# A change to a kernel

A Trainium2 kernel in raw Bass. Each change is traced through the code before it is run; then its result is given, and at the end why.

## The inputs

From the reference program:

~~~python
kernel_name = 'mk_gnn_preln_d4_gnn_r8_87c4cf'
~~~

The reference program's inputs, by name, type and shape:

~~~text
x: float32 [6250, 128]
src: int32 [206250]
dst: int32 [206250]
edge_attr_128: float32 [206250, 128]
edge_attr_2: float32 [206250, 2]
edge_weight: float32 [206250]
L1_gnn_mW1: float32 [258, 128]
L1_gnn_mb1: float32 [128]
L1_gnn_mW2: float32 [128, 128]
L1_gnn_mb2: float32 [128]
L1_gnn_uW1: float32 [256, 128]
L1_gnn_ub1: float32 [128]
L1_gnn_uW2: float32 [128, 128]
L1_gnn_ub2: float32 [128]
L1_gnn_gamma: float32 [128]
L1_gnn_beta: float32 [128]
L2_gnn_weight: float32 [128, 128]
L2_gnn_bias: float32 [128]
L3_gnn_W1: float32 [3, 128, 128]
L3_gnn_b1: float32 [3, 128]
L3_gnn_g1: float32 [3, 128]
L3_gnn_be1: float32 [3, 128]
L3_gnn_W2: float32 [3, 128, 128]
L3_gnn_b2: float32 [3, 128]
L3_gnn_g2: float32 [3, 128]
L3_gnn_be2: float32 [3, 128]
~~~

## The kernel

This version passes the check below. Parts that the changes do not touch are left out, as marked.

~~~python
from contextlib import ExitStack
import concourse.bass as bass
from concourse import mybir
FP32 = mybir.dt.float32
I32 = mybir.dt.int32
ALU = mybir.AluOpType
ACT = mybir.ActivationFunctionType
ENG = mybir.EngineType
NODES = 6250
EDGES = 206250
F = 128
P = 128
BLOCKS = -(-NODES // P)
# ... lines 14 to 17 left out
SG = -(-STEPS // P)
# ... lines 19 to 30 left out
LAYERS = 3
CHUNK = 4
CHUNKS = BLOCKS // CHUNK
C1 = CHUNKS + 1
WN = 2
WCOLS = WN * BLOCKS
# ... lines 37 to 43 left out
NP = BLOCKS * P
# ... lines 45 to 47 left out
def build_gnn(nc, x, src, dst, weight, attr128, attr2T, mW1, mb1, mW2, mb2, uW1, ub1, uW2, ub2, gamma, beta,
              W2g, bias2g, L3W1T, L3b1, L3g1, L3be1, L3W2T, L3b2, L3g2, L3be2, out):
    ctx = ExitStack()
    with ctx:
        def sb(name, shape, dt=FP32):
            return ctx.enter_context(nc.sbuf_tensor(name, shape, dt))
        def sem(name):
            return ctx.enter_context(nc.semaphore(name))
# ... lines 56 to 67 left out
        H = sb("H", [P, BLOCKS, F])
        ACC = sb("ACC", [P, BLOCKS, 2 * F + 1])
        T1 = sb("T1", [P, BLOCKS, F])
        BIG = sb("BIG", [P, 2 * NP])
        HT = BIG[:, 0:NP]
# ... lines 73 to 93 left out
        WR = ACCf[:, WG * (P + RUN):WG * (2 * P + RUN)]
        LOF = BIG[:, 0:WG * P]
        CODEF = BIG[:, WG * P:2 * WG * P]
# ... lines 97 to 100 left out
        OA = BIG[:, NP:NP + RING * QW * P].rearrange("p (s c) -> p s c", c=P)
        OR = T1f[:, WINDOWS:WINDOWS + RING * QW * 2 * WCOLS].rearrange("p (s c) -> p s c", c=2 * WCOLS)
        assert WINDOWS + RING * QW * 2 * WCOLS <= NP and NP + RING * QW * P <= 2 * NP - WINDOWS
        WB = [ACCf[:, k * NP:(k + 1) * NP] for k in range(2)]
        CB = [HT.bitcast(BF16)[:, k * NP:(k + 1) * NP] for k in range(2)]
# ... lines 106 to 111 stand in the diff
        ones = sb("ones", [P, P])
        epsc = sb("epsc", [P, 1])
        mW1s = sb("mW1s", [P, 2 * F])
# ... lines 115 to 119 left out
        lw1 = sb("lw1", [P, F])
        lw2 = sb("lw2", [P, F])
        bc = {}
# ... lines 123 to 125 left out
        g1c = sb("g1c", [P, 1])
        be1c = sb("be1c", [P, 1])
        b1r = sb("b1r", [1, F])
        b2r = sb("b2r", [1, F])
# ... lines 130 to 151 left out
        ST = sb("ST", [P, BLOCKS, 6])
        MV = sb("MV", [P, BLOCKS, 2])
        rstd = sb("rstd", [P, BLOCKS])
# ... lines 155 to 163 left out
        PS = [ctx.enter_context(nc.psum_tensor(f"ps{k}", [P, 512], FP32)) for k in range(8)]
        waits_passed = sem("waits_passed")
        fill_ready, consts, ident_zero = sem("fill_ready"), sem("consts"), sem("ident_zero")
        x_in, weights_in, layer_in = sem("x_in"), sem("weights_in"), sem("layer_weights_in")
# ... lines 168 to 175 left out
        pass_done = sem("pass_done")
# ... lines 177 to 180 left out
        hT_ps, hT_sb = sem("hT_in_psum"), sem("hT_in_sbuf")
        p_ps, p_sb, q_sb = sem("pq_in_psum"), sem("p_in_sbuf"), sem("q_in_sbuf")
        s_ready, sT_ps, sT_sb = sem("mean_hidden_ready"), sem("mean_hiddenT_in_psum"), sem("mean_hiddenT_in_sbuf")
# ... lines 184 to 192 stand in the diff
        wcode_ready, wturned, wcopied = sem("window_rows_ready"), sem("window_rows_turned"), sem("window_table_copied")
        over_ready, over_ps, flag_ready, flag_out = sem("overfull_ready"), sem("overfull_in_psum"), sem("flag_ready"), sem("flag_stored")
        hot_ready, hotw_ready = sem("window_onehots_ready"), sem("window_weighted_ready")
        group_ps, group_out = sem("group_in_psum"), sem("group_copied")
# ... lines 197 to 203 stand in the diff
        parts_ready = sem("h_parts_ready")
        general_sum, general_slots, general_hot, general_staged, general_init = (
            sem("general_sum_ready"), sem("general_slots_free"), sem("general_onehot_ready"), sem("general_indices_staged"), sem("general_pad"))
        general_out = sem("general_table_stored")
# ... lines 208 to 214 stand in the diff
                body(i * 2 + 1, CHUNK, 1)
            body(CHUNKS, 1, 0)
        def chunks_of_pe(body):
            for c in range(C1):
                body(c, CHUNK if c < CHUNKS else 1, c % 2)
        def pipeline(eng, lag, values, position):
# ... lines 221 to 223 left out
            with eng.Fori(1, BODIES) as i:
# ... lines 225 to 231 left out
        def wait_alone(eng, signal, value):
            eng.wait_ge(signal, value)
            eng.sem_inc(waits_passed, 1)
        def node_store(eng, dram, array, signal):
            eng.dma_start(dram[0:(BLOCKS - 1) * P, :].rearrange("(b p) f -> p b f", p=P),
                          array[:, 0:BLOCKS - 1, :]).then_inc(signal, 16)
            eng.dma_start(dram[(BLOCKS - 1) * P:NODES, :], array[0:LAST, BLOCKS - 1, :]).then_inc(signal, 16)
        def registers(engine, row, i, top, lag=0, n=U):
            _, values = nc.values_load_multi_w_load_instructions(
# ... lines 241 to 243 left out
        def blk(array, c, nb):
            return array[:, bass.ds(c * CHUNK, nb), :]
        def cols(array, c, nb):
            return array[:, bass.ds(c * CHUNK * P, nb * P)]
        def bank(pair, par, nb):
            return PS[pair + par][:, 0:nb * P]
        def bank3(pair, par, nb):
            return bank(pair, par, nb).rearrange("p (b f) -> p b f", f=F)
        def block_pairs(eng, body):
            with eng.Fori(0, BLOCKS // 2) as i:
# ... lines 254 to 259 stand in the diff
        def two_ways(eng, overfull, dense, general):
            with eng.If(overfull == 0):
                dense()
            with eng.Else():
                general()
# ... lines 265 to 270 left out
        def _(sp):
# ... lines 272 to 315 left out
            overfull = flag_of(ENG.SP, sp)
# ... lines 317 to 320 left out
            block_pairs(sp, store_block)
            sp.wait_ge(mat_out[0], 32 * 25)
            sp.wait_ge(mat_out[1], 32 * 24)
            def load_weights(base):
                def body(b, par, i):
                    sp.wait_ge(wsum_ps, base * BLOCKS + b + 1)
                    sp.dma_start(WIN[par], weight_mat[b, :, :]).then_inc(wblk_in[par], 16)
# ... lines 328 to 337 stand in the diff
            sp.wait_ge(h_ready, C1)
            two_ways(sp, overfull, lambda: load_weights(0), lambda: general_table(H, h_ready, C1))
            sp.wait_ge(p_sb, C1 + 1)
# ... lines 341 to 343 left out
            with sp.Fori(0, BODIES) as i:
                first = registers(ENG.SP, start_row, i, EDGES - P)
                for u in range(U):
                    k = u % SLOTS
                    sp.wait_ge(slots_free, i * U + (u + 1))
                    sp.dma_start(HE[:, k, F:2 * F], attr128[bass.ds(first[u], P), :]).then_inc(attr_in[k], 16)
                    sp.dma_start(A2[:, k, :], attr2T[:, bass.ds(first[u], P)]).then_inc(attr_in[k], 16)
            sp.wait_ge(sup_sb, C1 + 1)
# ... lines 352 to 358 stand in the diff
                               (bc["be2"][:, :], L3be2[bass.ds(l, 1), :].broadcast_to([P, F])),
                               (g1c[:, :], L3g1[bass.ds(l * F, F), :]), (be1c[:, :], L3be1[bass.ds(l * F, F), :])):
# ... lines 361 to 367 stand in the diff
        @block.gpsimd
        def _(pool):
            pool.memset(fill[:, :], FAR).then_inc(fill_ready, 1)
            pool.iota(iotai[:, :], pattern=[[1, P]], base=0, channel_multiplier=0).then_inc(fill_ready, 1)
            pool.memset(ones[:, :], 1.0).then_inc(fill_ready, 1)
            pool.iota(sveci[:, :], pattern=[[P, SG]], base=0, channel_multiplier=1).then_inc(consts, 1)
            pool.memset(ident[:, :], 0.0).then_inc(ident_zero, 1)
            pool.wait_ge(ident_zero, 1)
            pool.affine_select(out=ident[:, :], in_=ident[:, :], compare_op=ALU.not_equal, fill=1.0, base=0,
                               pattern=[[-1, P]], channel_multiplier=1).then_inc(consts, 1)
            pool.memset(epsc[:, :], EPS).then_inc(consts, 1)
            pool.memset(SRC[:, TROWS:TROWS + U], 0).then_inc(consts, 1)
            pool.iota(w2i[:, :], pattern=[[WN * P, WG]], base=0, channel_multiplier=WN).then_inc(consts, 1)
# ... lines 381 to 387 left out
            for g in range(WG):
                pool.indirect_dma_start(TD[:, g * P:(g + 1) * P], None, dst_rows, bass.IndirectOffsetOnAxis(ap=twi[:, g:g + 1], axis=0)).then_inc(td_in, 16)
            pool.wait_ge(wstart_ready, 1)
            for g in range(WG):
                for rows, to, n in ((src_rows, SR, P), (dst_rows, DR, RUN), (w_rows, WR, P)):
                    pool.indirect_dma_start(to[:, g * n:(g + 1) * n], None, rows.rearrange("t (c a) -> (t c) a", a=1),
                                            bass.IndirectOffsetOnAxis(ap=wstart[:, g:g + 1], axis=0)).then_inc(wrows_in, 16)
            pool.sem_inc(slots_free, SLOTS)
            pool.sem_inc(general_slots, SLOTS)
            pool.wait_ge(wcopied, WCOPIES)
            def weighted(b, par, i):
                pool.tensor_copy(WS[:, par, :], WW[:, bass.ds(b * WPB, WPB)]).then_inc(ws_ready, 1)
# ... lines 400 to 423 left out
            def general(at):
                wait_alone(pool, general_out, (at + 1) * 32)
                gathers(tables[0], at, general_staged, general_slots, general_gathered)
            nothing = lambda: pool.sem_inc(waits_passed, 1)
            overfull = flag_of(ENG.Pool, pool)
# ... lines 429 to 435 left out
        def _(act):
            for s in copied:
                if s not in (q_sb, agg_sb, o_sb, sup_sb):
                    act.sem_inc(s, 1)
            def stds(n):
                act.wait_ge(aggr_done, n * 6)
                act.activation(rstd[:, :], MV[:, :, 1], ACT.Sqrt, bias=epsc[:, 0:1]).then_inc(std_ready, 1)
            def relu_norm(n):
                act.wait_ge(norm_ready, n)
                def body(c, nb, par):
                    for j in range(nb):
                        b = c * CHUNK + j
                        last = act.activation(H[:, b, :], X[:, b, :], ACT.Relu, bias=nmr[:, bass.ds(b, 1)], scale=rstd[:, bass.ds(b, 1)])
                    last.then_inc(h_ready, 1)
                chunks(act, body)
            def copy_out(ready, done, to, pair, func=ACT.Copy, base=0, as_blocks=False, **kw):
                def body(c, nb, par):
                    act.wait_ge(ready, base + c + 1)
                    if as_blocks:
                        act.activation(blk(to, c, nb), bank3(pair, par, nb), func, **kw).then_inc(done, 1)
                    else:
                        act.activation(cols(to, c, nb), bank(pair, par, nb), func, **kw).then_inc(done, 1)
                chunks(act, body)
            act.wait_ge(consts, 5)
            stds(1)
            relu_norm(1)
            for k in range(3 * SG):
                act.wait_ge(turned, k + 1)
                act.activation((SRC, REL, WT)[k % 3][:, k // 3 * P:(k // 3 + 1) * P], PS[k % 4][:, 0:P], ACT.Copy).then_inc(turn_copied, 1)
            for k in range(WCOPIES):
                which, n = k % 3, min(4 * P, WINDOWS - k // 3 * 4 * P)
                act.wait_ge(wturned, k + 1)
# ... lines 468 to 474 stand in the diff
                    act.wait_ge(group_ps, b * GROUPS + q + 1 + RING)
                    for pair, to in ((q % 4, CB[par]), (4 + q % 4, WB[par])):
                        last = act.activation(
                            to.rearrange("p (h d) -> p h d", d=P)[:, :, q * QW * WN:(q + 1) * QW * WN].rearrange("p h (w j) -> p h w j", j=WN),
                            PS[pair][:, 0:QW * WCOLS].rearrange("p (w h j) -> p h w j", w=QW, j=WN), ACT.Copy)
                    last.then_inc(group_out, 1)
            act.wait_ge(flag_out, 16)
            block_pairs(act, group_copies)
            stds(2)
            relu_norm(2)
            copy_out(hT_ps, hT_sb, HT, 0)
            copy_out(p_ps, p_sb, T2n, 2, as_blocks=True)
            act.wait_ge(table_out, 32)
            overfull = flag_of(ENG.Activation, act)
            def act_step(i, u, _, on):
                if on(LAG_T):
                    v = (u - LAG_T) % U
                    act.wait_ge(dt_ps, i * U + (u - LAG_T + 1))
                    act.activation(DT[:, v % 2, :], PS[v % 2][:, 0:P], ACT.Copy).then_inc(dt_sb, 1)
# ... lines 494 to 500 left out
            copy_out(u_ps, u_sb, T2, 6, func=ACT.Relu, bias=ub1c[:, 0:1])
            stds(3)
            stds(4)
            relu_norm(4)
            copy_out(hT_ps, hT_sb, HT, 0, base=C1)
            stds(5)
            relu_norm(5)
            def parts(l):
                def first(c, nb, par):
                    act.activation(HP[:, bass.ds(c * CHUNK, nb), 0, :], blk(H, c, nb), ACT.Copy).then_inc(part1, 1)
                def second(c, nb, par):
# ... lines 512 to 533 stand in the diff
            pe.wait_ge(fill_ready, 3)
            for g in range(SG):
                pe.wait_ge(cmp_ready, g + 1)
                mm = pe.matmul(PS[7][:, 0:BLOCKS - 1], ones[:, :], cmp[:, g, :], start=(g == 0), stop=(g == SG - 1))
            mm.then_inc(tau_ready, 1)
            for k in range(3 * SG):
# ... lines 540 to 542 left out
                pe.transpose(PS[k % 4][:, 0:P], (SRCF, RELF, RW)[k % 3][:, k // 3, :], ident[:, :]).then_inc(turned, 1)
            for k in range(WCOPIES):
# ... lines 545 to 548 left out
                for g in range(k // 3 * 4, min(k // 3 * 4 + 4, WG)):
                    mm = pe.transpose(PS[k % 4][:, g % 4 * P:(g % 4 + 1) * P], (LOF, CODEF, WR)[k % 3][:, g * P:(g + 1) * P], ident[:, :])
                mm.then_inc(wturned, 1)
            pe.wait_ge(over_ready, 2)
            pe.matmul(PS[7][0:1, 0:WG], ones[:, 0:1], over[:, :], start=True, stop=True).then_inc(over_ps, 1)
            pe.wait_ge(flag_out, 16)
            pe.wait_ge(wcopied, WCOPIES)
            pe.sem_inc(group_ps, RING)
            def windows(b, par, i):
                for q in range(GROUPS):
# ... lines 559 to 561 left out
                    for j in range(QW):
                        k = q % RING * QW + j
                        pe.matmul(PS[q % 4][:, j * WCOLS:(j + 1) * WCOLS], OA[:, k, :], OR[:, k, 0:WCOLS], start=True, stop=True)
                        mm = pe.matmul(PS[4 + q % 4][:, j * WCOLS:(j + 1) * WCOLS], OA[:, k, :], OR[:, k, WCOLS:2 * WCOLS], start=True, stop=True)
                    mm.then_inc(group_ps, 1)
            block_pairs(pe, windows)
            pe.wait_ge(group_out, BLOCKS * GROUPS + 4)
            overfull = flag_of(ENG.PE, pe)
            def weight_products(base, array):
                def body(b, par, i):
                    pe.wait_ge(wblk_in[par], (i + 1) * 16 + base * 16 * (BLOCKS // 2 + 1 - par))
                    pe.wait_ge(wsum_used, base * BLOCKS + b + 1)
                    for h in range(BLOCKS):
# ... lines 575 to 590 stand in the diff
                        pe.wait_ge(general_gathered[u % SLOTS], (at * BODIES + i) * 32 + 16 * (u // SLOTS + 1))
                        pe.wait_ge(general_hot, at * STEPS + (i * U + u + 1))
                        pe.matmul(PS[4 + u % 4][:, 0:F], D[:, u % 4, :], G[:, u % SLOTS, :], start=True, stop=True).then_inc(general_sum, 1)
            def turn(ready, offset, ps, sb_, array, pair, base=0):
                def body(c, nb, par):
                    pe.wait_ge(ready, c + offset)
                    pe.wait_ge(sb_, base + c)
                    for j in range(nb):
                        mm = pe.transpose(PS[pair + par][:, j * P:(j + 1) * P], array[:, c * CHUNK + j, :], ident[:, :])
                    mm.then_inc(ps, 1)
                chunks_of_pe(body)
            def times(ready, offset, ps, sb_, arrayT, weights, pair, base=0, bias=None):
                def body(c, nb, par):
                    pe.wait_ge(ready, c + offset)
                    pe.wait_ge(sb_, base + c)
                    for j in range(nb):
                        to = PS[pair + par][:, j * P:(j + 1) * P]
                        if bias is not None:
                            pe.matmul(to, ones[0:1, :], bias, start=True, stop=False)
                        mm = pe.matmul(to, arrayT[:, bass.ds((c * CHUNK + j) * P, P)], weights, start=bias is None, stop=True)
                    mm.then_inc(ps, 1)
# ... lines 612 to 618 stand in the diff
            def pq(c, nb, par):
                pe.wait_ge(hT_sb, c + 2)
                pe.wait_ge(p_sb, c)
                pe.wait_ge(q_sb, c)
                for j in range(nb):
                    lhs = HT[:, bass.ds((c * CHUNK + j) * P, P)]
                    pe.matmul(PS[2 + par][:, j * P:(j + 1) * P], lhs, mW1s[:, 0:F], start=True, stop=True)
                    mm = pe.matmul(PS[4 + par][:, j * P:(j + 1) * P], lhs, mW1s[:, F:2 * F], start=True, stop=True)
                mm.then_inc(p_ps, 1)
            chunks_of_pe(pq)
            pe.wait_ge(regs_in, 96)
            pe.wait_ge(q_sb, C1 + 1)
            def pe_step(i, u, b, on):
                if on(LAG_T):
                    v = (u - LAG_T) % U
                    pe.wait_ge(onehot_ready, i * U + (u - LAG_T + 1))
                    pe.transpose(PS[v % 2][:, 0:P], D[:, v % DSLOTS, :], ident[:, :]).then_inc(dt_ps, 1)
                if on(LAG_PRE):
# ... lines 637 to 642 left out
                    pe.matmul(PS[2 + v % 2][:, 0:F], A2[:, v % SLOTS, :], mWcs[:, :], start=False, stop=True).then_inc(pre_ps, 1)
                if on(LAG_SUM):
                    v = (u - LAG_SUM) % U
                    pe.wait_ge(relu_done, i * U + (u - LAG_SUM + 1))
                    pe.matmul(PS[4 + v % 4][:, 0:2 * F + 1], D[:, v % DSLOTS, :], HE[:, v % SLOTS, :], start=True, stop=True).then_inc(sum_ready, 1)
# ... lines 648 to 650 left out
            turn(agg_sb, 2, aT_ps, aT_sb, ACC[:, :, 0:F], 4)
            def update(c, nb, par):
                pe.wait_ge(aT_sb, c + 2)
                pe.wait_ge(u_sb, c)
                pe.matmul(bank(6, par, nb), uW1s[:, 0, :], cols(HT, c, nb), start=True, stop=False)
                pe.matmul(bank(6, par, nb), uW1s[:, 1, :], cols(T2, c, nb), start=False, stop=True).then_inc(u_ps, 1)
            chunks_of_pe(update)
            times(u_sb, 2, o_ps, o_sb, T2, uW2s[:, :], 0)
            turn(h_ready, 2 * C1 + 1, hT_ps, hT_sb, H, 0, base=C1)
            times(hT_sb, C1 + 2, sup_ps, sup_sb, HT, Wgs[:, :], 2)
# ... lines 661 to 672 stand in the diff
            def link(ins):
                ins.then_inc(link_done, 1)
                links[0] += 1
                dve.wait_ge(link_done, links[0])
            for s in (q_sb, agg_sb, o_sb, sup_sb):
                dve.sem_inc(s, 1)
            def per_block(body):
                with dve.Fori(0, BLOCKS // 7) as i:
                    for j in range(7):
                        body(i * 7 + j)
            def statistics(array, n, wait=None):
                if wait is None:
                    per_block(lambda b: dve.bn_stats(ST[:, b, :], array[:, b, :]).then_inc(stats_done, 1))
                wait_alone(dve, stats_done, n * BLOCKS)
                steps = (lambda: dve.tensor_tensor(MV[:, :, 0], ST[:, :, 1], ST[:, :, 4], ALU.add),
                         lambda: dve.tensor_tensor(MV[:, :, 1], ST[:, :, 1], ST[:, :, 4], ALU.subtract),
                         lambda: dve.tensor_tensor(ST[:, :, 2], ST[:, :, 2], ST[:, :, 5], ALU.add),
                         lambda: dve.scalar_tensor_tensor(MV[:, :, 1], MV[:, :, 1], 0.25, MV[:, :, 1], ALU.mult, ALU.mult),
                         lambda: dve.tensor_scalar(MV[:, :, 0], MV[:, :, 0], 0.5, None, ALU.mult),
                         lambda: dve.scalar_tensor_tensor(MV[:, :, 1], ST[:, :, 2], 1.0 / F, MV[:, :, 1], ALU.mult, ALU.add))
                for k, step in enumerate(steps):
                    step().then_inc(aggr_done, 1)
                    dve.wait_ge(aggr_done, (n - 1) * len(steps) + (k + 1))
            def rstds(n):
                dve.wait_ge(std_ready, n)
                dve.reciprocal(rstd[:, :], rstd[:, :]).then_inc(part_done, 1)
                dve.wait_ge(part_done, n)
                dve.scalar_tensor_tensor(nmr[:, :], MV[:, :, 0], -1.0, rstd[:, :], ALU.mult, ALU.mult).then_inc(norm_ready, 1)
            link(dve.memset(X[:, BLOCKS - 1, :], 0.0))
            dve.sem_inc(acc_ready, 1)
# ... lines 703 to 757 left out
            dve.sem_inc(over_ready, 1)
# ... lines 759 to 763 left out
            dve.sem_inc(wcode_ready, 3)
# ... lines 765 to 768 left out
            def onehots(b, par, i):
                for q in range(GROUPS):
                    dve.wait_ge(group_ps, b * GROUPS + q + 1)
                    for j in range(QW):
                        k, w = q % RING * QW + j, bass.ds(b * WPB + q * QW + j, 1)
# ... lines 774 to 776 left out
            block_pairs(dve, onehots)
            dve.wait_ge(group_ps, BLOCKS * GROUPS + RING)
            overfull = flag_of(ENG.DVE, dve)
            def weight_sums(base, array):
                def body(b, par, i):
                    dve.wait_ge(wsum_ps, base * BLOCKS + b + 3)
# ... lines 783 to 789 stand in the diff
                def rest2(c, nb, par):
                    dve.wait_ge(part3, l * C1 + c + 1)
                    dve.tensor_tensor(HP[:, bass.ds(c * CHUNK, nb), 2, :], ACC[:, bass.ds(c * CHUNK, nb), 0:F], HP[:, bass.ds(c * CHUNK, nb), 1, :],
# ... lines 793 to 806 stand in the diff
                                         ALU.is_equal, ALU.mult if weighted else ALU.bypass).then_inc(signal, 1)
            def accumulate(i, u, at, to, width, sums, slots):
                dve.wait_ge(sums, at * STEPS + (i * U + u + 1))
                dve.wait_ge(slots, at * STEPS + (i * U + u + SLOTS))
                dve.tensor_tensor(to, to, PS[4 + u % 4][:, 0:width], ALU.add).then_inc(slots, 1)
            def pass_sums(at, array, weighted):
                with dve.Fori(0, BODIES) as i:
                    b = registers(ENG.DVE, blk_row, i, BLOCKS - 1)
                    for u in range(U + 2):
                        if u < U:
                            onehot(i, u, weighted)
                        if u >= 2:
                            accumulate(i, u - 2, at, array[:, b[u - 2], :], F, general_sum, general_slots)
                wait_alone(dve, general_slots, (at + 1) * STEPS + SLOTS)
# ... lines 821 to 824 left out
            def q_out(c, nb, par):
# ... lines 826 to 828 left out
                last.then_inc(q_sb, 1)
# ... lines 830 to 833 left out
            dve.sem_inc(acc_ready, 1)
            def dve_step(i, u, b, on):
                if on(0):
                    onehot(i, u, False, DSLOTS, onehot_ready)
                if on(LAG_PRE):
# ... lines 839 to 841 left out
                    dve.tensor_tensor(HE[:, v % SLOTS, 0:F], PS[2 + v % 2][:, 0:F], G[:, v % SLOTS, :], ALU.add).then_inc(hid_ready, 1)
# ... lines 843 to 862 left out
            wide = lambda n, nb: bc[n][:, :].rearrange("p (a f) -> p a f", a=1).broadcast_to([P, nb, F])
# ... lines 864 to 874 left out
            def normed(n, to, signal, base):
                wait_alone(dve, norm_ready, n)
                def body(c, nb, par):
                    for j in range(nb):
                        b = c * CHUNK + j
                        last = dve.tensor_scalar(to[:, b, :], to[:, b, :], MV[:, b, 0:1], rstd[:, bass.ds(b, 1)], ALU.subtract, ALU.mult)
                    last.then_inc(signal, 1)
                chunks(dve, body)
            def times_plus(array, scale, shift, plus, signal_a, a0, signal_b):
                def one(c, nb, par):
                    dve.tensor_tensor(blk(array, c, nb), blk(array, c, nb), wide(scale, nb), ALU.mult).then_inc(signal_a, 1)
                def two(c, nb, par):
                    dve.wait_ge(signal_a, a0 + c + 1)
                    dve.tensor_tensor(blk(array, c, nb), blk(array, c, nb), wide(shift, nb) if plus is None else blk(plus, c, nb),
                                      ALU.add).then_inc(signal_b, 1)
                chunks(dve, one)
                chunks(dve, two)
# ... lines 892 to 894 left out
            def add_to_x(c, nb, par):
                dve.wait_ge(o_sb, c + C1 + 2)
                dve.tensor_tensor(blk(X, c, nb), blk(X, c, nb), blk(T1, c, nb), ALU.add).then_inc(s_ready, 1)
# ... lines 898 to 901 left out
            def support_out(c, nb, par):
                dve.wait_ge(sup_ps, c + 1)
                dve.tensor_copy(blk(T1, c, nb), bank3(2, par, nb)).then_inc(sup_sb, 1)
            chunks(dve, support_out)
            def bias_init(c, nb, par):
                dve.tensor_copy(blk(H, c, nb), wide("bias2g", nb)).then_inc(s_ready, 1)
            dve.wait_ge(hT_sb, 2 * C1 + 1)
            chunks(dve, bias_init)
            dve.wait_ge(s_ready, 6 * C1)
            two_ways(dve, overfull, lambda: weight_sums(1, H), lambda: pass_sums(1, H, True))
            def relu_to_x(c, nb, par):
                dve.scalar_tensor_tensor(blk(X, c, nb), blk(H, c, nb), 0.0, blk(X, c, nb), ALU.max, ALU.add).then_inc(s_ready, 1)
            chunks(dve, relu_to_x)
            dve.wait_ge(s_ready, 7 * C1)
            statistics(X, 5)
# ... lines 917 to 945 stand in the diff
            dve.wait_ge(s_ready, 8 * C1)
            dve.sem_inc(out_ready, 1)
_INS = ["x", "src", "dst", "edge_weight", "edge_attr_128", "edge_attr_2", "L1_gnn_mW1", "L1_gnn_mb1", "L1_gnn_mW2", "L1_gnn_mb2",
# ... lines 949 to 970 left out
~~~

## The check

Each version is built for the chip and then run in the instruction-level simulator with its race detector on. The run must end, and the outputs must be finite and agree with the reference within bounds. A version can fail by a data race, a semaphore race, a deadlock, NaN or inf, wrong values, a read of memory that it has not written, or a refusal by the build. The simulator fills memory that was never written with NaN and refuses most reads of bytes that still belong to an earlier tile. The race detector takes semaphore waits and drains, with what follows from them, as order. Queue order serves between TensorE's matmuls and transposes, except in the row-tile case below; on another engine it does not order a compute instruction's write after an earlier compute instruction's read, whatever the distance. It also counts as data races, when nothing orders them, two engines on one PSUM bank and 32-partition quadrant, reads included; two matmuls from different row tiles of one tiling mode into one bank and quadrant; and two Pool instructions in which different Q7 cores both read or both write the same 16 partitions, the cores being counted from each operand's start partition. A wait on an engine's compute instruction covers its earlier compute instructions. Most reads of SBUF or PSUM bytes last written under another tensor's name are refused, padding included.

## Change 1, to the kernel above

~~~diff
--- before.py
+++ after.py
@@ -106,6 +106,7 @@
         WIN = [BIG[:, k * NP:(k + 1) * NP] for k in range(2)]
         HP = BIG[:, 0:3 * NP // 2].bitcast(BF16).rearrange("p (b k f) -> p b k f", k=3, f=F)
         CIN = [BIG[:, 3 * NP // 2:2 * NP].bitcast(BF16), REL_WT[:, 0:NP // 2].bitcast(BF16)]
+        NB_O, NB_OT, NB_Z, NB_ZT, NB_Y, NB_S = ([ACC[:, 2 * k + par, 0:F] for par in range(2)] for k in range(6))
         ident = sb("ident", [P, P])
         iota = sb("iota", [P, P])
         iotai = T1[:, 1, :].bitcast(I32)
@@ -184,9 +185,12 @@
         agg_ps, agg_sb, aT_ps, aT_sb = sem("agg_in_psum"), sem("agg_in_sbuf"), sem("aggT_in_psum"), sem("aggT_in_sbuf")
         u_ps, u_sb, o_ps, o_sb = sem("updT_in_psum"), sem("updT_in_sbuf"), sem("upd_in_psum"), sem("upd_in_sbuf")
         sup_ps, sup_sb = sem("support_in_psum"), sem("support_in_sbuf")
-        oT_ps, oT_sb, z_ps, z_sb = sem("outT_in_psum"), sem("outT_in_sbuf"), sem("z_in_psum"), sem("z_in_sbuf")
+        oT_ps, oT_sb, z_ps = sem("outT_in_psum"), sem("outT_in_sbuf"), sem("z_in_psum")
+        z_stats, z_aggr, z_std, z_rstd = sem("z_stats_ready"), sem("z_mean_var_ready"), sem("z_std_ready"), sem("z_rstd_ready")
+        y_stats, y_aggr, y_std, y_rstd = sem("y_stats_ready"), sem("y_mean_var_ready"), sem("y_std_ready"), sem("y_rstd_ready")
         zn_ready, zT_ps, zT_sb = sem("z_normed"), sem("zT_in_psum"), sem("zT_in_sbuf")
-        y_ps, y_sb, yn_ready, gelu_done = sem("y_in_psum"), sem("y_in_sbuf"), sem("y_normed"), sem("layer_out_ready")
+        y_ps, y_normed, y_scaled, yn_ready = sem("y_in_psum"), sem("y_normed"), sem("y_scaled"), sem("y_plus_h_ready")
+        h_shifted, gelu_done = sem("h_shifted"), sem("layer_out_ready")
         layer_used, out_ready, out_stored = sem("layer_weights_used"), sem("out_ready"), sem("out_stored")
         dlast_out, dlb_in = sem("dlast_stored"), sem("dlast_rows_in")
         tw_ready, td_in, wstart_ready, wrows_in = sem("window_tile_ready"), sem("window_tile_in"), sem("window_start_ready"), sem("window_rows_in")
@@ -197,7 +201,7 @@
         mat_out = [sem(f"matrix_block_stored{k}") for k in range(2)]
         wblk_in = [sem(f"weight_block_in{k}") for k in range(2)]
         cblk_in = [sem(f"count_block_in{k}") for k in range(2)]
-        wsum_ps, wsum_used, csum_ps, csum_used = sem("dense_sum_ready"), sem("dense_sum_used"), sem("count_sum_ready"), sem("count_sum_used")
+        wsum_ps, wsum_used, csum_ps, osum_ready = sem("dense_sum_ready"), sem("dense_sum_used"), sem("count_sum_ready"), sem("out_sum_ready")
         ws_ready = sem("block_weights_staged")
         csum_part = sem("count_sum_part_added")
         part1, part2, part3 = sem("h_part1_ready"), sem("h_rest1_ready"), sem("h_part2_ready")
@@ -208,7 +212,7 @@
         general_gathered = [sem(f"general_gathered{k}") for k in range(SLOTS)]
         gathered = [sem(f"gathered{k}") for k in range(SLOTS)]
         attr_in = [sem(f"attr_in{k}") for k in range(SLOTS)]
-        copied = (hT_sb, p_sb, q_sb, sT_sb, agg_sb, aT_sb, u_sb, o_sb, sup_sb, oT_sb, z_sb, zT_sb, y_sb)
+        copied = (hT_sb, p_sb, q_sb, sT_sb, agg_sb, aT_sb, u_sb, o_sb, sup_sb)
         def chunks(eng, body):
             with eng.Fori(0, CHUNKS // 2) as i:
                 body(i * 2, CHUNK, 0)
@@ -254,6 +258,22 @@
                 body(i * 2, 0, i)
                 body(i * 2 + 1, 1, i)
             body(BLOCKS - 1, 0, BLOCKS // 2)
+        def staggered(eng, stages):
+            head = -(-max(lag for lag, _ in stages) // 2) + 1
+            def apart(b):
+                for lag, body in stages:
+                    if 0 <= b - lag < BLOCKS:
+                        body(b - lag, (b - lag) % 2, (b - lag) // 2)
+            for b in range(2 * head):
+                apart(b)
+            with eng.Fori(head, BLOCKS // 2) as i:
+                for u in range(2):
+                    for lag, body in stages:
+                        body(i * 2 + (u - lag), (u - lag) % 2, i + (u - lag) // 2)
+            for b in range(BLOCKS - 1, BLOCKS + max(lag for lag, _ in stages)):
+                apart(b)
+        def again(v):
+            return not isinstance(v, int) or v >= 2
         def flag_of(engine, eng):
             eng.wait_ge(flag_out, 16)
             return nc.values_load(flag_tab[0:1, 0:1], engines=[engine], min_val=0, max_val=P * WG)
@@ -328,10 +348,16 @@
                 block_pairs(sp, body)
             def load_counts(l):
                 sp.wait_ge(wsum_used, 2 * BLOCKS + 2)
-                def body(b, par, i):
-                    sp.wait_ge(csum_ps, l * BLOCKS + b + 1)
+                def body(b, par, _):
+                    if again(b):
+                        sp.wait_ge(csum_ps, l * BLOCKS + (b - 1))
                     sp.dma_start(CIN[par], count_mat[b, :, :]).then_inc(cblk_in[par], 16)
-                block_pairs(sp, body)
+                body(0, 0, 0)
+                body(1, 1, 0)
+                with sp.Fori(1, BLOCKS // 2) as i:
+                    body(i * 2, 0, i)
+                    body(i * 2 + 1, 1, i)
+                body(BLOCKS - 1, 0, BLOCKS // 2)
             def general_table(array, signal, count):
                 wait_alone(sp, signal, count)
                 node_store(sp, tables[0], array, general_out)
@@ -352,7 +378,7 @@
             two_ways(sp, overfull, lambda: load_weights(1), lambda: general_table(T1, sup_sb, C1 + 1))
             with sp.Fori(0, LAYERS) as l:
                 wait_alone(sp, layer_used, l)
-                wait_alone(sp, gelu_done, l * C1)
+                wait_alone(sp, gelu_done, l * BLOCKS)
                 for to, of in ((lw1[:, :], L3W1T[bass.ds(l * F, F), :]), (lw2[:, :], L3W2T[bass.ds(l * F, F), :]),
                                (b1r[:, :], L3b1[bass.ds(l, 1), :]), (b2r[:, :], L3b2[bass.ds(l, 1), :]),
                                (bc["g2"][:, :], L3g2[bass.ds(l, 1), :].broadcast_to([P, F])),
@@ -361,7 +387,7 @@
                     sp.dma_start(to, of).then_inc(layer_in, 16)
                 sp.wait_ge(slots_free, STEPS + SLOTS)
                 sp.wait_ge(h_ready, 4 * C1)
-                two_ways(sp, overfull, lambda: load_counts(l), lambda: general_table(H, gelu_done, l * C1))
+                two_ways(sp, overfull, lambda: load_counts(l), lambda: general_table(H, gelu_done, l * BLOCKS))
             sp.wait_ge(out_ready, 1)
             node_store(sp, out, X, out_stored)
             sp.wait_ge(out_stored, 32)
@@ -468,7 +494,6 @@
                 act.activation((LO, CODE, WW)[which][:, k // 3 * 4 * P:k // 3 * 4 * P + n], PS[k % 4][:, 0:n], ACT.Copy).then_inc(wcopied, 1)
             act.sem_inc(group_out, 4)
             act.sem_inc(wsum_used, 2)
-            act.sem_inc(csum_used, 2)
             def group_copies(b, par, i):
                 act.wait_ge(mat_out[par], i * 32)
                 for q in range(GROUPS):
@@ -512,22 +537,33 @@
                     act.wait_ge(part2, l * C1 + c + 1)
                     act.activation(HP[:, bass.ds(c * CHUNK, nb), 1, :], ACC[:, bass.ds(c * CHUNK, nb), 0:F], ACT.Copy).then_inc(part3, 1)
                 act.wait_ge(h_ready, 4 * C1)
-                wait_alone(act, gelu_done, l * C1)
+                wait_alone(act, gelu_done, l * BLOCKS)
                 chunks(act, first)
                 chunks(act, second)
             with act.Fori(0, LAYERS) as l:
+                done = lambda v: l * BLOCKS + (v + 1)
+                def turned_sum(v, par, _):
+                    act.wait_ge(oT_ps, done(v))
+                    if again(v):
+                        act.wait_ge(z_ps, done(v - 2))
+                    act.activation(NB_OT[par], PS[2][:, par * P:(par + 1) * P], ACT.Copy).then_inc(oT_sb, 1)
+                def gelu_z(v, par, _):
+                    act.wait_ge(zT_ps, done(v))
+                    if again(v):
+                        act.wait_ge(y_ps, done(v - 2))
+                    act.activation(NB_ZT[par], PS[3][:, par * P:(par + 1) * P], ACT.Gelu, bias=be1c[:, 0:1], scale=g1c[:, 0:1]).then_inc(zT_sb, 1)
+                def std_z(v, par, _):
+                    act.wait_ge(z_aggr, done(v))
+                    act.activation(rstd[:, par:par + 1], MV[:, par, 1:2], ACT.Sqrt, bias=epsc[:, 0:1]).then_inc(z_std, 1)
+                def std_y(v, par, _):
+                    act.wait_ge(y_aggr, done(v))
+                    act.activation(rstd[:, 2 + par:3 + par], MV[:, 2 + par, 1:2], ACT.Sqrt, bias=epsc[:, 0:1]).then_inc(y_std, 1)
+                def layer_out(v, par, _):
+                    act.wait_ge(yn_ready, done(v))
+                    act.activation(H[:, v, :], NB_Y[par], ACT.Gelu).then_inc(gelu_done, 1)
                 two_ways(act, overfull, lambda: parts(l), lambda: act.sem_inc(waits_passed, 1))
-                copy_out(oT_ps, oT_sb, HT, 0, base=l * C1)
-                copy_out(z_ps, z_sb, T1, 2, base=l * C1, as_blocks=True)
-                stds(l * 2 + 6)
-                act.wait_ge(layer_in, l * 128 + 128)
-                copy_out(zT_ps, zT_sb, HT, 4, func=ACT.Gelu, base=l * C1, bias=be1c[:, 0:1], scale=g1c[:, 0:1])
-                copy_out(y_ps, y_sb, T1, 6, base=l * C1, as_blocks=True)
-                stds(l * 2 + 7)
-                def layer_out(c, nb, par):
-                    act.wait_ge(yn_ready, l * C1 + c + 1)
-                    act.activation(blk(H, c, nb), blk(T1, c, nb), ACT.Gelu).then_inc(gelu_done, 1)
-                chunks(act, layer_out)
+                wait_alone(act, layer_in, l * 128 + 128)
+                staggered(act, ((1, turned_sum), (3, gelu_z), (2, std_z), (4, std_y), (4, layer_out)))
         @block.tensor
         def _(pe):
             pe.wait_ge(consts, 5)
@@ -575,16 +611,6 @@
                         mm = pe.matmul(PS[par][:, 0:F], WIN[par][:, h * P:(h + 1) * P], array[:, h, :], start=(h == 0), stop=(h == BLOCKS - 1))
                     mm.then_inc(wsum_ps, 1)
                 block_pairs(pe, body)
-            def count_products(l):
-                def body(b, par, i):
-                    pe.wait_ge(cblk_in[par], (i + 1) * 16 + l * (16 * (BLOCKS // 2 + 1 - par)))
-                    pe.wait_ge(csum_used, l * BLOCKS + b + 1)
-                    for h in range(BLOCKS):
-                        mm = pe.matmul(PS[par][:, 0:3 * F], CIN[par][:, h * P:(h + 1) * P], HP[:, h, :, :].rearrange("p k f -> p (k f)"),
-                                       start=(h == 0), stop=(h == BLOCKS - 1))
-                    mm.then_inc(csum_ps, 1)
-                wait_alone(pe, parts_ready, (l + 1) * C1)
-                block_pairs(pe, body)
             def step_sums(at):
                 with pe.Fori(0, BODIES) as i:
                     for u in range(U):
@@ -612,7 +638,6 @@
                 chunks_of_pe(body)
             pe.wait_ge(weights_in, 16 * 15)
             pe.sem_inc(wsum_ps, 2)
-            pe.sem_inc(csum_ps, 2)
             pe.wait_ge(h_ready, C1)
             two_ways(pe, overfull, lambda: weight_products(0, H), lambda: step_sums(0))
             turn(h_ready, C1 + 1, hT_ps, hT_sb, H, 0)
@@ -661,12 +686,46 @@
             pe.wait_ge(sup_sb, C1 + 1)
             two_ways(pe, overfull, lambda: weight_products(1, T1), lambda: step_sums(1))
             with pe.Fori(0, LAYERS) as l:
-                two_ways(pe, overfull, lambda: count_products(l), lambda: step_sums(l + 2))
-                pe.wait_ge(layer_in, l * 128 + 128)
-                turn(pass_done, l * C1 + 1, oT_ps, oT_sb, T1, 0, base=l * C1)
-                times(oT_sb, l * C1 + 2, z_ps, z_sb, HT, lw1[:, :], 2, base=l * C1, bias=b1r[:, :])
-                turn(zn_ready, l * C1 + 1, zT_ps, zT_sb, T1, 4, base=l * C1)
-                times(zT_sb, l * C1 + 2, y_ps, y_sb, HT, lw2[:, :], 6, base=l * C1, bias=b2r[:, :])
+                done = lambda v: l * BLOCKS + (v + 1)
+                def products(b, par, i):
+                    pe.wait_ge(cblk_in[par], (i + 1) * 16 + l * (16 * (BLOCKS // 2 + 1 - par)))
+                    if again(b):
+                        pe.wait_ge(osum_ready, done(b - 2))
+                    for h in range(BLOCKS):
+                        mm = pe.matmul(PS[par][:, 0:3 * F], CIN[par][:, h * P:(h + 1) * P], HP[:, h, :, :].rearrange("p k f -> p (k f)"),
+                                       start=(h == 0), stop=(h == BLOCKS - 1))
+                    mm.then_inc(csum_ps, 1)
+                def turn_sum(v, par, _):
+                    pe.wait_ge(osum_ready, done(v))
+                    if again(v):
+                        pe.wait_ge(oT_sb, done(v - 2))
+                    pe.transpose(PS[2][:, par * P:(par + 1) * P], NB_O[par], ident[:, :]).then_inc(oT_ps, 1)
+                def times_w1(v, par, _):
+                    pe.wait_ge(oT_sb, done(v))
+                    if again(v):
+                        pe.wait_ge(zn_ready, done(v - 2))
+                    pe.matmul(PS[4 + par][:, 0:F], ones[0:1, :], b1r[:, :], start=True, stop=False)
+                    pe.matmul(PS[4 + par][:, 0:F], NB_OT[par], lw1[:, :], start=False, stop=True).then_inc(z_ps, 1)
+                def turn_z(v, par, _):
+                    pe.wait_ge(zn_ready, done(v))
+                    if again(v):
+                        pe.wait_ge(zT_sb, done(v - 2))
+                    pe.transpose(PS[3][:, par * P:(par + 1) * P], NB_Z[par], ident[:, :]).then_inc(zT_ps, 1)
+                def times_w2(v, par, _):
+                    pe.wait_ge(zT_sb, done(v))
+                    if again(v):
+                        pe.wait_ge(y_normed, done(v - 2))
+                    pe.matmul(PS[6 + par][:, 0:F], ones[0:1, :], b2r[:, :], start=True, stop=False)
+                    pe.matmul(PS[6 + par][:, 0:F], NB_ZT[par], lw2[:, :], start=False, stop=True).then_inc(y_ps, 1)
+                nodes = ((1, turn_sum), (2, times_w1), (3, turn_z), (4, times_w2))
+                def dense():
+                    wait_alone(pe, parts_ready, (l + 1) * C1)
+                    staggered(pe, ((0, products),) + nodes)
+                def general():
+                    step_sums(l + 2)
+                    staggered(pe, nodes)
+                wait_alone(pe, layer_in, l * 128 + 128)
+                two_ways(pe, overfull, dense, general)
         @block.vector
         def _(dve):
             links = [0]
@@ -783,7 +842,7 @@
                     dve.tensor_tensor(array[:, b, :], array[:, b, :], PS[par][:, 0:F], ALU.add).then_inc(wsum_used, 1)
                 block_pairs(dve, body)
                 dve.wait_ge(wsum_used, (base + 1) * BLOCKS + 2)
-            def count_sums(l):
+            def rest_parts(l):
                 def rest1(c, nb, par):
                     dve.wait_ge(part1, l * C1 + c + 1)
                     dve.tensor_tensor(ACC[:, bass.ds(c * CHUNK, nb), 0:F], blk(H, c, nb), HP[:, bass.ds(c * CHUNK, nb), 0, :], ALU.subtract).then_inc(part2, 1)
@@ -793,14 +852,6 @@
                                       ALU.subtract).then_inc(parts_ready, 1)
                 chunks(dve, rest1)
                 chunks(dve, rest2)
-                def body(b, par, i):
-                    dve.wait_ge(csum_ps, l * BLOCKS + b + 3)
-                    for k in (2, 1, 0):
-                        dve.tensor_tensor(T1[:, b, :], T1[:, b, :], PS[par][:, k * F:(k + 1) * F], ALU.add).then_inc(csum_used if k == 0 else csum_part, 1)
-                        if k:
-                            dve.wait_ge(csum_part, (l * BLOCKS + b) * 2 + 3 - k)
-                block_pairs(dve, body)
-                wait_alone(dve, csum_used, (l + 1) * BLOCKS + 2)
             def onehot(i, u, weighted, slots=4, signal=general_hot):
                 col = bass.ds(i * U + u, 1)
                 return dve.tensor_scalar(D[:, u % slots, :], iota[:, :], REL[:, col], WT[:, col] if weighted else None,
@@ -917,29 +968,66 @@
             rstds(5)
             dve.wait_ge(h_ready, 4 * C1)
             with dve.Fori(0, LAYERS) as l:
-                wait_alone(dve, gelu_done, l * C1)
-                def out_init(c, nb, par):
-                    dve.tensor_tensor(blk(T1, c, nb), blk(H, c, nb), ACC[:, bass.ds(c * CHUNK, nb), F:2 * F], ALU.add).then_inc(agg_sb, 1)
-                chunks(dve, out_init)
-                wait_alone(dve, agg_sb, (l + 2) * C1 + 1)
-                two_ways(dve, overfull, lambda: count_sums(l), lambda: pass_sums(l + 2, T1, False))
-                dve.sem_inc(pass_done, C1)
-                wait_alone(dve, z_sb, (l + 1) * C1 + 1)
-                statistics(T1, l * 2 + 6)
-                rstds(l * 2 + 6)
-                normed(l * 2 + 6, T1, zn_ready, 0)
-                wait_alone(dve, y_sb, (l + 1) * C1 + 1)
-                statistics(T1, l * 2 + 7)
-                rstds(l * 2 + 7)
+                done = lambda v: l * BLOCKS + (v + 1)
+                wait_alone(dve, gelu_done, l * BLOCKS)
                 wait_alone(dve, layer_in, l * 128 + 128)
-                def shifted_h(c, nb, par):
-                    dve.tensor_tensor(blk(H, c, nb), blk(H, c, nb), wide("be2", nb), ALU.add).then_inc(q_sb, 1)
-                chunks(dve, shifted_h)
-                normed(l * 2 + 7, T1, q_sb, 0)
-                wait_alone(dve, q_sb, (l * 3 + 3) * C1 + 1)
-                times_plus(T1, "g2", None, H, q_sb, (l * 3 + 3) * C1 + 1, yn_ready)
+                def out_sum(v, par, _):
+                    if again(v):
+                        dve.wait_ge(oT_ps, done(v - 2))
+                    dve.tensor_tensor(NB_O[par], H[:, v, :], ACC[:, v, F:2 * F], ALU.add).then_inc(csum_part, 1)
+                    dve.wait_ge(csum_ps, done(v))
+                    for n, k in enumerate((2, 1, 0)):
+                        dve.wait_ge(csum_part, (l * BLOCKS + v) * 3 + (n + 1))
+                        dve.tensor_tensor(NB_O[par], NB_O[par], PS[par][:, k * F:(k + 1) * F], ALU.add).then_inc(osum_ready if k == 0 else csum_part, 1)
+                def general_out_sum(v, par, _):
+                    if again(v):
+                        dve.wait_ge(oT_ps, done(v - 2))
+                    dve.tensor_copy(NB_O[par], T1[:, v, :]).then_inc(osum_ready, 1)
+                def stats_z(v, par, _):
+                    dve.wait_ge(z_ps, done(v))
+                    dve.bn_stats(ST[:, par, :], PS[4 + par][:, 0:F]).then_inc(z_stats, 1)
+                    wait_alone(dve, z_stats, done(v))
+                    dve.bn_aggr(MV[:, par, :], ST[:, par, :]).then_inc(z_aggr, 1)
+                def stats_y(v, par, _):
+                    dve.wait_ge(y_ps, done(v))
+                    dve.bn_stats(ST[:, 2 + par, :], PS[6 + par][:, 0:F]).then_inc(y_stats, 1)
+                    wait_alone(dve, y_stats, done(v))
+                    dve.bn_aggr(MV[:, 2 + par, :], ST[:, 2 + par, :]).then_inc(y_aggr, 1)
+                def shift_h(v, par, _):
+                    dve.tensor_tensor(NB_S[par], H[:, v, :], bc["be2"][:, :], ALU.add).then_inc(h_shifted, 1)
+                def norm_z(v, par, _):
+                    dve.wait_ge(z_std, done(v))
+                    dve.reciprocal(rstd[:, par:par + 1], rstd[:, par:par + 1]).then_inc(z_rstd, 1)
+                    dve.wait_ge(z_rstd, done(v))
+                    if again(v):
+                        dve.wait_ge(zT_ps, done(v - 2))
+                    dve.tensor_scalar(NB_Z[par], PS[4 + par][:, 0:F], MV[:, par, 0:1], rstd[:, par:par + 1], ALU.subtract, ALU.mult).then_inc(zn_ready, 1)
+                def norm_y(v, par, _):
+                    dve.wait_ge(y_std, done(v))
+                    dve.reciprocal(rstd[:, 2 + par:3 + par], rstd[:, 2 + par:3 + par]).then_inc(y_rstd, 1)
+                    dve.wait_ge(y_rstd, done(v))
+                    if again(v):
+                        dve.wait_ge(gelu_done, done(v - 2))
+                    dve.tensor_scalar(NB_Y[par], PS[6 + par][:, 0:F], MV[:, 2 + par, 0:1], rstd[:, 2 + par:3 + par], ALU.subtract, ALU.mult).then_inc(y_normed, 1)
+                    dve.wait_ge(y_normed, done(v))
+                    dve.tensor_tensor(NB_Y[par], NB_Y[par], bc["g2"][:, :], ALU.mult).then_inc(y_scaled, 1)
+                    dve.wait_ge(y_scaled, done(v))
+                    dve.wait_ge(h_shifted, done(v))
+                    dve.tensor_tensor(NB_Y[par], NB_Y[par], NB_S[par], ALU.add).then_inc(yn_ready, 1)
+                nodes = ((2, stats_z), (4, stats_y), (4, shift_h), (2, norm_z), (4, norm_y))
+                def dense():
+                    rest_parts(l)
+                    staggered(dve, ((0, out_sum),) + nodes)
+                def general():
+                    def out_init(c, nb, par):
+                        dve.tensor_tensor(blk(T1, c, nb), blk(H, c, nb), ACC[:, bass.ds(c * CHUNK, nb), F:2 * F], ALU.add).then_inc(agg_sb, 1)
+                    chunks(dve, out_init)
+                    wait_alone(dve, agg_sb, (l + 2) * C1 + 1)
+                    pass_sums(l + 2, T1, False)
+                    staggered(dve, ((0, general_out_sum),) + nodes)
+                two_ways(dve, overfull, dense, general)
                 dve.sem_inc(layer_used, 1)
-            dve.wait_ge(gelu_done, LAYERS * C1)
+            dve.wait_ge(gelu_done, LAYERS * BLOCKS)
             def final(c, nb, par):
                 dve.tensor_tensor(blk(X, c, nb), blk(X, c, nb), blk(H, c, nb), ALU.add).then_inc(s_ready, 1)
             chunks(dve, final)
~~~

### Trace

1. The diff, in order.
 - `NB_O` to `NB_S`: twelve [P, F] buffers in ACC blocks 0 to 11, columns 0:F.
 - Semaphores: `z_sb`, `y_sb` and `csum_used` go. z/y stats, aggr, std and rstd, `y_normed`, `y_scaled`, `h_shifted` and `osum_ready` come. `copied` loses five entries.
 - `staggered` and `again`: a software pipeline over 49 blocks.
 - SP: `load_counts` waits on `csum_ps` with a new offset; `gelu_done` counts per block.
 - ACT: per-block copy of PS[2], Gelu of PS[3], square roots into `rstd`, Gelu into H.
 - PE: products into PS[0..1], transposes into the halves of PS[2] and PS[3], matmuls into PS[4..5] and PS[6..7].
 - DVE: `rest_parts`, `out_sum`, statistics from PSUM, normalisation, and a general branch.

2. Loop coverage. NODES 6250 gives BLOCKS = 49, CHUNKS = 12, C1 = 13. The maximum lag is 4 on all three engines, so head = 3. `apart` covers b = 0..5, the loop with i = 3..23 covers b = 6..47, and the tail covers b = 48..52. For lag 3 and u = 0 the body gets 2i-3, parity (-3)%2 = 1 and index i-2, which is consistent. Every stage handles 0..48 once.

3. Do the count loads overwrite a block in use? Block b waits `csum_ps >= l*49 + (b - 1)`, meaning product b-2 has finished, and that product is the last user of CIN[par]. Blocks 0 and 1 of a later layer follow the SP wait on `gelu_done`, which follows every product of the earlier layer. `wblk_in` is untouched. PE waits 16 per parity load: layer 0 has 25 loads for parity 0 and 24 for parity 1, which matches `BLOCKS // 2 + 1 - par`. Closed.

4. Do the NB buffers collide with the ACC parts? `rest2` reads ACC 0:F. PE waits `parts_ready >= (l+1)*13`, incremented by `rest2`, before any product. Between `rest2`'s first read and DVE's first `NB_O` write, DVE waits only on part3. On DVE, queue order alone would not order that write after `rest2`'s read of ACC block 0. No printed `parts_ready` wait stands on DVE: `rest_parts(l)` ends with `chunks(dve, rest2)`, and `out_sum(0)` writes ACC block 0, columns 0:F, straight after it. Does another wait cover the read? `rest2` for chunk c waits part3, which ACT raises, and that covers only ACT's read and DVE's rest1. `csum_ps` is waited only after the first NB_O write. The removed code had written T1 here, not ACC. The check states that on an engine other than TensorE queue order does not order a write after an earlier read. This is one unordered write-after-read pair: rest2 chunk 0 reads ACC[:, 0:4, 0:F], and `out_sum(0)` writes ACC[:, 0, 0:F].

5. Could the two engines meet in bank PS[2]? PE has `pe.transpose(PS[2][:, par * P:(par + 1) * P], NB_O[par], ...)`, and ACT has `act.activation(NB_OT[par], PS[2][:, par * P:(par + 1) * P], ...)`. Each PS tensor is 512 fp32, one 2 KiB bank, so both parities share bank 2 and all four quadrants. The Trainium skill's PSUM page says that two engines on one bank and quadrant collide even at disjoint columns.

6. First trips on PE. At b = 1: products(1), then turn_sum(0), which raises `oT_ps` to 1. At b = 2: products(2) waits `osum_ready >= 1`, then turn_sum(1) waits `osum_ready >= 2`; `again(1)` is false, so no `oT_sb` wait. times_w1(0), the first PE wait on `oT_sb`, comes after turn_sum(1) in the stage order. On ACT, turned_sum(0) waits only `oT_ps >= 1` and reads columns 0:128. Does `osum_ready = 2` imply that read? DVE's out_sum(1) follows out_sum(0) and needs `csum_ps >= 2`; stats_z(0) comes at DVE's b = 2, after both. None depends on ACT's copy. The transpose of 1 and the copy of 0 are unordered.

7. Middle trip, v = 10. turn_sum(10) runs at PE's b = 11 and waits `oT_sb` for block 8. PE's earlier times_w1(8) waits the same value. `osum_ready` for 10 comes at DVE's b = 10; DVE before it has met z_std(7) at its b = 9, raised by ACT at its b = 9 after turned_sum(8). `zT_sb` for block 6 likewise comes from ACT's b = 9. turned_sum(9), at ACT's b = 10, is covered by nothing. The pair repeats through v = 48.

8. PS[3] has the same layout. turn_z(v) waits `zn_ready` of v and `zT_sb` of v-2. At PE's b = 4, turn_z(1) runs before times_w2(0), the first wait on `zT_sb`. Meanwhile gelu_z(0) reads PS[3]. DVE's norm_z(1) waits z_std(1), issued on ACT at its b = 3 after gelu_z(0) in `((1, turned_sum), (3, gelu_z), (2, std_z), ...)`. A wait on an engine's compute instruction covers its earlier compute instructions, so z_std(1) covers gelu_z(0), and zn_ready(1) follows it. In general z_std(v) at ACT's b = v+2 covers gelu_z(v-1). PS[3] is therefore ordered, which PS[2] is not.

9. PS[4+par] and PS[6+par] are one bank per parity. PE's reuse waits `zn_ready` or `y_normed` of v-2, after both DVE reads. PS[par] reuse waits `osum_ready` of v-2. These close.

10. Is there a cycle? DVE at b needs csum_ps(b), z_ps(b-2) and y_ps(b-4), all from PE's iteration b. PE at b needs osum(b-1), oT_sb(b-2), zn(b-3) and zT_sb(b-4), all from iteration b-1 of the other engines. ACT at b needs PE's and DVE's work of b, with statistics ahead of the norms. There is no cycle.

11. Operands and values. `bn_stats` reads fp32 PSUM and gives 6 values; `bn_aggr` gives 2. Transposes are fp32 in SBUF to PSUM. No DVE instruction has two PSUM tensor inputs. Bias matmul and product form one group per bank. `csum_part` reaches 3v+1, +2 and +3 only if there are three increments a block, but k = 0 goes to `osum_ready`. Per block: one from the first add, then k = 2 and k = 1, three in all; the waits ask 3v+1, 3v+2 and 3v+3. They agree.

12. Weighing: no build fault or stall appears. The PS[2] pair is present in both the dense and the general branch, unordered on every schedule, and is a PE write against an ACT read of one bank. The ACC pair of step 4 falls in the same class, in the dense branch. The forecast is a data race, a PSUM bank conflict on PS[2] being the surest part.

Verdict before the run: it fails with a data race (chance of passing: 4 in 100).

### Result

The version failed with a data race.

~~~text
RaceCondition: Single-core race (core 0)
WRITE(ACC) without proper synchronization with prior op READ(ACC) which is DVE instruction #12136, but this WRITE is only synchronized with DVE instructions through #12135.
Prior Instruction I-13508 : DVE TensorTensor out=[dt.bfloat16@BIG_set:R[DVE_tmp_13529][[25088, 128], [384, 4], [1, 128]]] in=[dt.float32@ACC_set:R[DVE_tmp_13515][[12593, 128], [257, 4], [1, 128]], dt.bfloat16@BIG_set:R[DVE_tmp_13523][[25088, 128], [384, 4], [1, 128]]] op=AluOpType.subtract  update:S[h_parts_ready]++1
Current Instruction I-13565 : DVE TensorTensor out=[dt.float32@ACC_set:[[12593, 128], [1, 128]]] in=[dt.float32@H_set:[[6272, 128], [1, 128]], dt.float32@ACC_set+128:[[12593, 128], [1, 128]]] op=AluOpType.add  update:S[count_sum_part_added]++1
~~~

## Why change 1 failed

Another version passed the same check. Against the failing version (the hunks that bear on the fault; one other is left out):

~~~diff
--- before.py
+++ after.py
@@ -546,12 +546,12 @@
                     act.wait_ge(oT_ps, done(v))
                     if again(v):
                         act.wait_ge(z_ps, done(v - 2))
-                    act.activation(NB_OT[par], PS[2][:, par * P:(par + 1) * P], ACT.Copy).then_inc(oT_sb, 1)
+                    act.activation(NB_OT[par], PS[2][:, 0:P], ACT.Copy).then_inc(oT_sb, 1)
                 def gelu_z(v, par, _):
                     act.wait_ge(zT_ps, done(v))
                     if again(v):
                         act.wait_ge(y_ps, done(v - 2))
-                    act.activation(NB_ZT[par], PS[3][:, par * P:(par + 1) * P], ACT.Gelu, bias=be1c[:, 0:1], scale=g1c[:, 0:1]).then_inc(zT_sb, 1)
+                    act.activation(NB_ZT[par], PS[3][:, 0:P], ACT.Gelu, bias=be1c[:, 0:1], scale=g1c[:, 0:1]).then_inc(zT_sb, 1)
                 def std_z(v, par, _):
                     act.wait_ge(z_aggr, done(v))
                     act.activation(rstd[:, par:par + 1], MV[:, par, 1:2], ACT.Sqrt, bias=epsc[:, 0:1]).then_inc(z_std, 1)
@@ -697,9 +697,9 @@
                     mm.then_inc(csum_ps, 1)
                 def turn_sum(v, par, _):
                     pe.wait_ge(osum_ready, done(v))
-                    if again(v):
-                        pe.wait_ge(oT_sb, done(v - 2))
-                    pe.transpose(PS[2][:, par * P:(par + 1) * P], NB_O[par], ident[:, :]).then_inc(oT_ps, 1)
+                    if not isinstance(v, int) or v:
+                        pe.wait_ge(oT_sb, done(v - 1))
+                    pe.transpose(PS[2][:, 0:P], NB_O[par], ident[:, :]).then_inc(oT_ps, 1)
                 def times_w1(v, par, _):
                     pe.wait_ge(oT_sb, done(v))
                     if again(v):
@@ -994,6 +994,8 @@
                     wait_alone(dve, y_stats, done(v))
                     dve.bn_aggr(MV[:, 2 + par, :], ST[:, 2 + par, :]).then_inc(y_aggr, 1)
                 def shift_h(v, par, _):
+                    if again(v):
+                        dve.wait_ge(yn_ready, done(v - 2))
                     dve.tensor_tensor(NB_S[par], H[:, v, :], bc["be2"][:, :], ALU.add).then_inc(h_shifted, 1)
                 def norm_z(v, par, _):
                     dve.wait_ge(z_std, done(v))
@@ -1017,6 +1019,7 @@
                 nodes = ((2, stats_z), (4, stats_y), (4, shift_h), (2, norm_z), (4, norm_y))
                 def dense():
                     rest_parts(l)
+                    wait_alone(dve, parts_ready, (l + 1) * C1)
                     staggered(dve, ((0, out_sum),) + nodes)
                 def general():
                     def out_init(c, nb, par):
~~~

In the dense branch `rest_parts(l)` ends with `chunks(dve, rest2)`, whose subtraction reads `ACC[:, bass.ds(c * CHUNK, nb), 0:F]`. `out_sum(0)` follows and writes `NB_O[0]`, which is ACC block 0, columns 0:F. The current instruction writes ACC at offset 0. The prior one has a register address, but its four-block span can overlap that write only as chunk 0.

DVE waits `part3` in between, which orders ACT's work, not DVE's own read. The `csum_ps` wait, which would bring `parts_ready` back through PE, comes after the first write, and `again(0)` is false. The deciding rule is the check's: queue order on DVE does not order a write after an earlier read. The message agrees, with the read at #12136 and order only through #12135.

In the passing kernel `rest2` stood too, but the sums after it went to T1. The repair's `wait_alone(dve, parts_ready, (l + 1) * C1)` waits for all 13 `rest2` instructions and truly orders the pair.

For this pair a chip is likely unharmed (not run): the Trainium skill's VectorE page puts the next operation after the last input is consumed, and its hazard is read-after-write, though it also says an unheld operation starts earlier. The PS[2] pair, which this message does not name, is a separate matter: by the PSUM page it is an error where the two accesses coincide in time.

On a chip. Only the checker objects to this; by the code and the pages no harm to the result on a chip follows (not run).

The trace in hindsight. The forecast was right, and step 4 decided it: it names the same read and write as the message. Step 1 is false: "`copied` loses five entries"; it loses four, `oT_sb`, `z_sb`, `zT_sb` and `y_sb`, going from 13 to 9. Step 12 put PS[2] first; the message reports ACC. The result leaves the PS[2] doubt of steps 5 to 7 open, since no message names it. By the code it is real, and the passing version lacks it: `turn_sum` now waits `oT_sb` for v-1. The trace never tested the reuse of `NB_S`; the DVE wait on `y_normed` in `norm_y` of v-1 already covers the read of v-2. No step rested on left-out lines.

To carry over. When a change puts scratch buffers over an array that earlier code on the same non-TensorE engine still reads, look for a wait that covers that last read before the first scratch write, especially in the first trip, where reuse waits are skipped.
